# A change to a kernel

A Trainium2 kernel in Tile for eight cores. Each change is traced through the code before it is run; then its result is given, and at the end why.

## The inputs

From the reference program:

~~~python
kernel_name = 'mk_seq_postln_d1_jaxref_r4_ce2c85'
~~~

The reference program's inputs, by name, type and shape, before any split over the cores:

~~~text
L0_attn_x: bfloat16 [1, 4096, 256]
L0_attn_W_in: bfloat16 [1024, 256]
L0_attn_W_conv: bfloat16 [512, 1, 4]
L0_attn_b_conv: bfloat16 [512]
L0_attn_W_dt: bfloat16 [512, 512]
L0_attn_b_dt: bfloat16 [512]
L0_attn_W_B: bfloat16 [16, 512]
L0_attn_W_C: bfloat16 [16, 512]
L0_attn_A_log: bfloat16 [512, 16]
L0_attn_W_out: bfloat16 [256, 512]
L0_ffn_router_weight: bfloat16 [32, 256]
L0_ffn_e_score_bias: bfloat16 [32]
L0_ffn_gate_up_proj: bfloat16 [32, 256, 256]
L0_ffn_down_proj: bfloat16 [32, 256, 128]
L0_ffn_shared_gate_w: bfloat16 [256, 256]
L0_ffn_shared_up_w: bfloat16 [256, 256]
L0_ffn_shared_down_w: bfloat16 [256, 256]
~~~

## The kernel

This version passes the check below. Lines that stand in the diff are not repeated here, as marked.

~~~python
import numpy as np
from concourse import mybir
import concourse.bass as bass
F = mybir.dt.float32
B = mybir.dt.bfloat16
ALU = mybir.AluOpType
# ... lines 7 to 40 stand in the diff
        tc.sbuf_pool(name="w", bufs=1) as wp,
        tc.sbuf_pool(name="st", bufs=2) as st,
# ... lines 43 to 103 stand in the diff
            if ev[0] % 2:
                V.tensor_copy(dst, src)
            else:
# ... lines 107 to 124 stand in the diff
        for k in range(2):
            P.transpose(t[:, k, 0:12], xhm[:, 128 * k:128 * k + 128], ident[0:12, 0:12])
        evac(xT[:, :, :, 0:3], t[:, 0:2, 0:12].rearrange("p k (j m) -> p k j m", j=NJ))
        wcf = wp.tile([128, 4, 4], F, name="wcf")
        V.tensor_copy(wcf[:], wconv[:])
# ... lines 130 to 136 stand in the diff
            for c2 in range(2):
                for o in range(4):
# ... lines 139 to 161 stand in the diff
            for b2 in range(2):
                ps = pm.tile([128, 2, 256], F, name="xi_ps", tag="mm")
# ... lines 164 to 173 stand in the diff
                for q, xi in enumerate((xi_hi, xi_lo)):
                    for k in range(4):
                        P.matmul(ca[:, b, :], dg[:, b, k, :], xi[:, b, k:k + 128], start=False, stop=(q == 1 and k == 3))
            th = fr.tile([128, 4, 128], F, name="th")
            S.activation(th[:], ca[:], AF.Tanh, scale=0.5)
            u2 = fr.tile([128, 4, 128], F, name="u2")
            V.scalar_tensor_tensor(u2[:], th[:], 1.0, ca[:], ALU.add, ALU.mult)
# ... lines 181 to 314 stand in the diff
            mv = bk.tile([128, 2], F, name="bmv")
            V.bn_aggr(mv[:], stt[:])
            ve = bk.tile([128, 1], F, name="ve")
            V.tensor_scalar(ve[:], mv[:, 1:2], 1e-5, None, ALU.add)
# ... lines 319 to 332 stand in the diff
                for b in range(4):
                    P.matmul(op[:], gg[:, b, :], woutT[:, b, :], start=(n == 0), stop=(n == 7))
                    n += 1
            r = bk.tile([128, 256], F, name="r")
# ... lines 337 to 342 stand in the diff
            xth = bk.tile([128, 2, 128], B, name="xth")
            xtl = bk.tile([128, 2, 128], B, name="xtl")
            S.copy(xth[:], xtp[:])
            V.tensor_tensor(xtl[:], xtp[:], xth[:], ALU.subtract)
            lg = pm.tile([128, 32], F, name="lg", tag="mm")
            n = 0
            for xx in (xth, xtl):
# ... lines 350 to 355 stand in the diff
            V.tensor_scalar(nmx[:], mx[:], -1.0, None, ALU.mult)
            pe_ = bk.tile([128, 32], F, name="pe_")
            sm = bk.tile([128, 1], F, name="sm")
            S.activation(pe_[:], lg[:], AF.Exp, bias=nmx[:], accum_out=sm[:])
            rc = bk.tile([128, 1], F, name="rc")
            V.reciprocal(rc[:], sm[:])
            pn = bk.tile([128, 32], F, name="pn")
            V.tensor_scalar(pn[:], pe_[:], rc[:], None, ALU.mult)
            co = bk.tile([128, 32], F, name="co")
            V.tensor_tensor(co[:], pn[:], ebias[:], ALU.add)
            t8 = bk.tile([128, 8], F, name="t8")
            V.max(t8[:], co[:])
            ws = bk.tile([128, 32], F, name="ws")
            wsum = bk.tile([128, 1], F, name="wsum")
            V.scalar_tensor_tensor(ws[:], co[:], t8[:, 5:6], pn[:], ALU.is_ge, ALU.mult, accum_out=wsum[:])
            V.tensor_scalar(wsum[:], wsum[:], 1e-12, None, ALU.max)
            rw = bk.tile([128, 1], F, name="rw")
            V.reciprocal(rw[:], wsum[:])
            wb = bk.tile([128, 32], B, name="wb")
            V.tensor_scalar(wb[:], ws[:], rw[:], 0.5, ALU.mult, ALU.mult)
            wtp = pm.tile([32, 128], B, name="wtp", tag="mm")
# ... lines 377 to 431 stand in the diff
~~~

## The check

Each version is built for the chip and then run in the instruction-level simulator with its race detector on. The run must end, and the outputs must be finite and agree with the reference within bounds. A version can fail by a data race, a semaphore race, a deadlock, NaN or inf, wrong values, a read of memory that it has not written, or a refusal by the build. The simulator fills memory that was never written with NaN and refuses most reads of bytes that still belong to an earlier tile. Tile gives a tile its slot at its first write; tiles of one tag take their slots in the order in which the code first writes them, while other ready work may be reordered; a deadlock over slots is found when the kernel is built. The race detector takes semaphore waits and drains, with what follows from them, as order. Queue order serves between TensorE's matmuls and transposes, except in the row-tile case below; on another engine it does not order a compute instruction's write after an earlier compute instruction's read, whatever the distance. It also counts as data races, when nothing orders them, two engines on one PSUM bank and 32-partition quadrant, reads included; two matmuls from different row tiles of one tiling mode into one bank and quadrant; and two Pool instructions in which different Q7 cores both read or both write the same 16 partitions, the cores being counted from each operand's start partition. A wait on an engine's compute instruction covers its earlier compute instructions. Most reads of SBUF or PSUM bytes last written under another tensor's name are refused, padding included.

## Change 1, to the kernel above

~~~diff
--- before.py
+++ after.py
@@ -7,34 +7,40 @@
 AF = mybir.ActivationFunctionType
 GROUPS = [list(range(8))]
 NJ = 4
+ALL = ("core_a", "core_b", "hbm")
 def input_shard_spec():
-    return {}
+    return {"L0_ffn_gate_up_proj": (ALL, None, None), "L0_ffn_down_proj": (ALL, None, None)}
 def _consts():
     k = np.arange(128)
     ident = np.eye(128, dtype=np.float32)
-    m = np.arange(128)
-    sel = np.zeros((128, 8, 128), np.float32)
-    for g in range(8):
-        sel[:, g, :] = (k[:, None] % 64) == (8 * g + m[None, :] // 16)
-    selbc = np.zeros((128, 2, 128), np.float32)
-    selbc[:64, 0, :] = (k[:64, None] % 32) == (m[None, :] % 16)
-    selbc[:64, 1, :] = (k[:64, None] % 32) == (16 + m[None, :] % 16)
     ysel = np.zeros((128, 8, 64), np.float32)
     for g in range(8):
         ysel[:, g, :] = (8 * g + k[:, None] // 16) == np.arange(64)[None, :]
-    cb = np.concatenate([sel.reshape(128, -1), selbc.reshape(128, -1)], 1)
     mask = np.ones((8, 12), np.float32)
     mask[0, 0:3] = 0.0
-    return ident, cb, ysel.reshape(128, -1), mask
+    return ident, ysel.reshape(128, -1), mask
+def _weave(main, sides):
+    live = [[g, at, rate, 0.0] for g, at, rate in sides]
+    for i, _ in enumerate(main):
+        for s in live:
+            if i >= s[1] and s[0] is not None:
+                s[3] += s[2]
+                while s[3] >= 1.0 and s[0] is not None:
+                    s[3] -= 1.0
+                    if next(s[0], "end") == "end":
+                        s[0] = None
+    for s in live:
+        if s[0] is not None:
+            for _ in s[0]:
+                pass
 def kernel(tc, ins, outs):
     nc = tc.nc
     V, G, S, P, Y = nc.vector, nc.gpsimd, nc.scalar, nc.tensor, nc.sync
     I = {k.replace("L0_", ""): v for k, v in ins.items()}
     x = I["attn_x"]
     out = outs[0]
-    ident_c, cb_c, ysel_c, mask_c = _consts()
+    ident_c, ysel_c, mask_c = _consts()
     ident_d = nc.inline_tensor(ident_c, name="c_ident")
-    cb_d = nc.inline_tensor(cb_c, name="c_cb")
     ysel_d = nc.inline_tensor(ysel_c, name="c_ysel")
     mask_d = nc.inline_tensor(mask_c, name="c_mask")
     with (
@@ -43,61 +49,45 @@
         tc.sbuf_pool(name="fr", bufs=1) as fr,
         tc.sbuf_pool(name="sc", bufs=3) as sc,
         tc.sbuf_pool(name="bk", bufs=1) as bk,
-        tc.psum_pool(name="pbc", bufs=2) as pbc,
         tc.psum_pool(name="py", bufs=1) as py,
-        tc.psum_pool(name="pm", bufs=2) as pm,
-        tc.psum_pool(name="pa", bufs=1) as pa,
+        tc.psum_pool(name="pm", bufs=4) as pm,
+        tc.psum_pool(name="pa", bufs=2) as pa,
     ):
+        identf = wp.tile([128, 128], F, name="identf")
+        S.dma_start(out=identf[:], in_=ident_d[:])
+        win_n = st.tile([128, 4, 256], B, name="win_n", tag="gn", bufs=2)
+        wi = I["attn_W_in"][:, :].rearrange("(c p) h -> p c h", p=128)
+        S.dma_start(out=win_n[:], in_=wi[:, 0:4])
         pid = Y.partition_id()
         xn = wp.tile([128, NJ, 256], B, name="xn")
         x4 = x[0].rearrange("(j r p) h -> r p j h", j=NJ, r=8)
+        Y.dma_start(out=xn[:], in_=x4[bass.ds(pid, 1)].rearrange("a p j h -> (a p) j h"))
         xh = wp.tile([12, 256], B, name="xh")
-        Y.dma_start(out=xn[:], in_=x4[bass.ds(pid, 1)].rearrange("a p j h -> (a p) j h"))
         xf = x[0]
-        prev = ((pid + 7) % 8) * 128 + 125
-        Y.dma_start(out=xh[0:3, :], in_=xf[bass.ds(prev, 3), :])
-        for j in range(1, NJ):
-            Y.dma_start(out=xh[3 * j:3 * j + 3, :], in_=xf[bass.ds(pid * 128 + (1024 * j - 3), 3), :])
+        xm = xf.rearrange("(m i) h -> m i h", i=128)[:, 125:128, :]
+        Y.dma_start(out=xh[3:12, :].rearrange("(j i) h -> j i h", i=3), in_=xm[bass.ds(pid + 7, 3, 8)])
+        Y.dma_start(out=xh[0:3, :], in_=xf[bass.ds(((pid + 7) % 8) * 128 + 125, 3), :])
         mk = wp.tile([12, 1], F, name="mk")
         Y.dma_start(out=mk[:], in_=mask_d[bass.ds(pid, 1), :].rearrange("a p -> p a"))
-        ident = wp.tile([128, 128], B, name="ident")
-        G.dma_start(out=ident[:], in_=ident_d[:])
-        identf = wp.tile([128, 128], F, name="identf")
-        S.dma_start(out=identf[:], in_=ident_d[:])
-        win_n = st.tile([128, 8, 256], B, name="win_n", tag="gn", bufs=3)
-        S.dma_start(out=win_n[:], in_=I["attn_W_in"][:, :].rearrange("(c p) h -> p c h", p=128))
         wconv = wp.tile([128, 4, 4], B, name="wconv")
         S.dma_start(out=wconv[:], in_=I["attn_W_conv"][:, 0, :].rearrange("(b p) k -> p b k", p=128))
-        wdt_n = st.tile([128, 4, 512], B, name="wdt_n", tag="gn", bufs=3)
+        wdt_n = st.tile([128, 4, 512], B, name="wdt_n", tag="gn4", bufs=1)
         S.dma_start(out=wdt_n[:], in_=I["attn_W_dt"][:, :].rearrange("(c p) h -> p c h", p=128))
-        wbc_n = st.tile([64, 512], B, name="wbc_n", bufs=1)
-        for q in range(2):
-            Y.dma_start(out=wbc_n[32 * q:32 * q + 16, :], in_=I["attn_W_B"][:, :])
-            Y.dma_start(out=wbc_n[32 * q + 16:32 * q + 32, :], in_=I["attn_W_C"][:, :])
         brow = wp.tile([1, 2, 512], B, name="brow")
         Y.dma_start(out=brow[:, 0, :], in_=I["attn_b_conv"][:].unsqueeze(0))
         Y.dma_start(out=brow[:, 1, :], in_=I["attn_b_dt"][:].unsqueeze(0))
-        cb = wp.tile([128, 10, 128], B, name="cb")
-        G.dma_start(out=cb[:], in_=cb_d[:, :].rearrange("p (a m) -> p a m", m=128))
-        alog = wp.tile([128, 8], B, name="alog")
-        al = I["attn_A_log"][:, :].rearrange("(b s a d) n -> s d n b a", b=4, s=8, a=2)
-        for b_ in range(4):
-            for a_ in range(2):
-                Y.dma_start(out=alog[:, 2 * b_ + a_:2 * b_ + a_ + 1],
-                            in_=al[bass.ds(pid, 1), :, :, b_, a_].rearrange("s d n -> (s d n)").unsqueeze(1))
+        wbc_n = st.tile([32, 512], B, name="wbc_n", bufs=1)
+        Y.dma_start(out=wbc_n[0:16, :], in_=I["attn_W_B"][:, :])
+        Y.dma_start(out=wbc_n[16:32, :], in_=I["attn_W_C"][:, :])
+        alog = wp.tile([8, 128], B, name="alog")
+        al = I["attn_A_log"][:, :].flatten().rearrange("(b s a q) -> s b a q", b=4, s=8, a=2)
+        Y.dma_start(out=alog[:].rearrange("(b a) q -> b a q", a=2), in_=al[bass.ds(pid, 1)].rearrange("s b a q -> (s b) a q"))
+        winz_n = st.tile([128, 4, 256], B, name="winz_n", tag="gn", bufs=2)
+        Y.dma_start(out=winz_n[:], in_=wi[:, 4:8])
         ysel = wp.tile([128, 8, 64], F, name="ysel")
         S.dma_start(out=ysel[:], in_=ysel_d[:, :].rearrange("p (a m) -> p a m", m=64))
-        wout_n = st.tile([128, 2, 512], B, name="wout_n", tag="dn", bufs=3)
-        Y.dma_start(out=wout_n[:], in_=I["attn_W_out"][:, :].rearrange("(c p) h -> p c h", p=128))
-        rt_n = st.tile([32, 256], B, name="rt_n", bufs=1)
-        Y.dma_start(out=rt_n[:], in_=I["ffn_router_weight"][:, :])
-        ebias_b = wp.tile([128, 32], B, name="ebias_b")
-        Y.dma_start(out=ebias_b[:], in_=I["ffn_e_score_bias"][:].partition_broadcast(128))
-        sg_n = st.tile([128, 2, 2, 256], B, name="sg_n", tag="dn", bufs=3)
-        Y.dma_start(out=sg_n[:, 0], in_=I["ffn_shared_gate_w"][:, :].rearrange("(c p) h -> p c h", p=128))
-        Y.dma_start(out=sg_n[:, 1], in_=I["ffn_shared_up_w"][:, :].rearrange("(c p) h -> p c h", p=128))
-        sd_n = st.tile([128, 2, 256], B, name="sd_n", bufs=1)
-        Y.dma_start(out=sd_n[:], in_=I["ffn_shared_down_w"][:, :].rearrange("(c p) h -> p c h", p=128))
+        ident = wp.tile([128, 128], B, name="ident")
+        V.tensor_copy(ident[:], identf[:])
         ev = [0]
         def evac(dst, src):
             ev[0] += 1
@@ -107,18 +97,20 @@
                 S.copy(dst, src)
         def tbank():
             return pm.tile([128, 8, 128], B, name="tb", tag="mm")
-        winT = wp.tile([128, 2, 1024], B, name="winT")
-        for k in range(2):
-            t = tbank()
-            for c in range(8):
-                P.transpose(t[:, c, :], win_n[:, c, 128 * k:128 * k + 128], ident[:])
-            evac(winT[:, k, :].rearrange("p (c m) -> p c m", c=8), t[:])
+        winT = wp.tile([128, 2, 2, 512], B, name="winT")
+        def prep_win(half, src):
+            t = tbank()
+            for k in range(2):
+                for c in range(4):
+                    P.transpose(t[:, 4 * k + c, :], src[:, c, 128 * k:128 * k + 128], ident[:])
+            evac(winT[:, half].rearrange("p k (c m) -> p (k c) m", c=4), t[:])
         xT = wp.tile([128, 2, NJ, 131], B, name="xT")
         t = tbank()
         for j in range(NJ):
             for k in range(2):
                 P.transpose(t[:, 4 * k + j, :], xn[:, j, 128 * k:128 * k + 128], ident[:])
         evac(xT[:, :, :, 3:131], t[:].rearrange("p (k j) m -> p k j m", k=2))
+        prep_win(0, win_n)
         xhm = wp.tile([12, 256], B, name="xhm")
         V.tensor_scalar(xhm[:], xh[:], mk[:], None, ALU.mult)
         t = tbank()
@@ -130,7 +122,7 @@
         dg = wp.tile([128, 4, 4, 128], B, name="dg")
         for b in range(4):
             for k in range(4):
-                V.tensor_scalar(dg[:, b, k, :], ident[:], wcf[:, b, k:k + 1], None, ALU.mult)
+                (V if k < 2 else G).tensor_scalar(dg[:, b, k, :], ident[:], wcf[:, b, k:k + 1], None, ALU.mult)
         wdtT = wp.tile([128, 4, 512], B, name="wdtT")
         for cc in range(2):
             t = tbank()
@@ -139,23 +131,25 @@
                     ci = 2 * cc + c2
                     P.transpose(t[:, 4 * c2 + o, :], wdt_n[:, o, 128 * ci:128 * ci + 128], ident[:])
             evac(wdtT[:, 2 * cc:2 * cc + 2, :].rearrange("p c (o m) -> p (c o) m", o=4), t[:])
-        wbcT = wp.tile([128, 4, 64], B, name="wbcT")
+        wbcT = wp.tile([128, 4, 2, 8, 16], B, name="wbcT")
         t = tbank()
         for c in range(4):
-            P.transpose(t[:, c, 0:64], wbc_n[:, 128 * c:128 * c + 128], ident[0:64, 0:64])
-        evac(wbcT[:], t[:, 0:4, 0:64])
+            P.transpose(t[:, c, 0:32], wbc_n[:, 128 * c:128 * c + 128], ident[0:32, 0:32])
+        for i in range(2):
+            (V.tensor_copy if i else S.copy)(wbcT[:, :, i], t[:, 0:4, 16 * i:16 * i + 16].unsqueeze(2).to_broadcast([128, 4, 8, 16]))
         brow2 = wp.tile([1, 512], B, name="brow2")
         V.tensor_scalar(brow2[:], brow[:, 1, :], 2.0, None, ALU.mult)
         ones1 = wp.tile([1, 128], B, name="ones1")
         V.memset(ones1[:], 1.0)
-        aneg = wp.tile([128, 8], F, name="aneg")
-        S.activation(aneg[:], alog[:], AF.Exp)
-        V.tensor_scalar(aneg[:], aneg[:], -1.0, None, ALU.mult)
-        ebias = wp.tile([128, 32], F, name="ebias")
-        V.tensor_copy(ebias[:], ebias_b[:])
         mhalf = wp.tile([128, 1], F, name="mhalf")
         V.memset(mhalf[:], -0.5)
-        recvs, bcs, szs = [], [], []
+        aneg = wp.tile([128, 8], F, name="aneg")
+        t = tbank()
+        P.transpose(t[:, 0, 0:8], alog[:], ident[0:8, 0:8])
+        S.activation(aneg[:], t[:, 0, 0:8], AF.Exp)
+        V.tensor_scalar(aneg[:], aneg[:], -1.0, None, ALU.mult)
+        prep_win(1, winz_n)
+        recvs, bcs = [], []
         def front(j):
             xi_hi = fr.tile([128, 4, 131], B, name="xi_hi")
             xi_lo = fr.tile([128, 4, 131], B, name="xi_lo")
@@ -164,10 +158,11 @@
                 for b in range(2):
                     bb = 2 * b2 + b
                     for k in range(2):
-                        P.matmul(ps[:, b, 0:131], winT[:, k, 128 * bb:128 * bb + 128], xT[:, k, j, :],
+                        P.matmul(ps[:, b, 0:131], winT[:, 0, k, 128 * bb:128 * bb + 128], xT[:, k, j, :],
                                  start=(k == 0), stop=(k == 1))
                 S.copy(xi_hi[:, 2 * b2:2 * b2 + 2, :], ps[:, :, 0:131])
                 V.tensor_tensor(xi_lo[:, 2 * b2:2 * b2 + 2, :], ps[:, :, 0:131], xi_hi[:, 2 * b2:2 * b2 + 2, :], ALU.subtract)
+            yield
             ca = pm.tile([128, 4, 128], F, name="ca", tag="mm")
             for b in range(4):
                 P.matmul(ca[:, b, :], brow[:, 0, 128 * b:128 * b + 128], ones1[:], start=True, stop=False)
@@ -181,134 +176,138 @@
             uh = fr.tile([128, 4, 128], B, name="uh")
             ul = fr.tile([128, 4, 128], B, name="ul")
             V.tensor_copy(uh[:], u2[:])
-            G.tensor_tensor(ul[:], u2[:], uh[:], ALU.subtract)
+            V.tensor_tensor(ul[:], u2[:], uh[:], ALU.subtract)
+            yield
             dtp = pm.tile([128, 4, 128], F, name="dtp", tag="mm")
             for b in range(4):
                 P.matmul(dtp[:, b, :], brow2[:, 128 * b:128 * b + 128], ones1[:], start=True, stop=False)
                 for q, uu in enumerate((uh, ul)):
                     for c in range(4):
                         P.matmul(dtp[:, b, :], wdtT[:, c, 128 * b:128 * b + 128], uu[:, c, :], start=False, stop=(q == 1 and c == 3))
-            bcp = pm.tile([64, 128], F, name="bcp", tag="mm")
-            for q, uu in enumerate((uh, ul)):
-                for c in range(4):
-                    P.matmul(bcp[:], wbcT[:, c, :], uu[:, c, :], start=(q == 0 and c == 0), stop=(q == 1 and c == 3))
-            bch = fr.tile([64, 128], B, name="bch")
-            bcm = fr.tile([64, 128], B, name="bcm", bufs=2)
-            S.copy(bch[:], bcp[:])
-            V.tensor_copy(bcm[0:32, :], bch[0:32, :])
-            V.tensor_tensor(bcm[32:64, :], bcp[32:64, :], bch[32:64, :], ALU.subtract)
-            dt = fr.tile([128, 4, 128], F, name="dt")
-            S.activation(dt[:], dtp[:], AF.Softplus, scale=0.5)
-            w = fr.tile([128, 4, 128], F, name="w")
-            V.scalar_tensor_tensor(w[:], u2[:], 0.125, dt[:], ALU.mult, ALU.mult)
-            pay = fr.tile([128, 2, 4, 2, 128], B, name="pay", bufs=1)
-            S.copy(pay[:, 0, :, 0, :], dt[:])
-            V.tensor_copy(pay[:, 0, :, 1, :], w[:])
-            G.tensor_tensor(pay[:, 1, :, 0, :], dt[:], pay[:, 0, :, 0, :], ALU.subtract)
-            G.tensor_tensor(pay[:, 1, :, 1, :], w[:], pay[:, 0, :, 1, :], ALU.subtract)
-            recv = fr.tile([128, 8, 256], B, name="recv", bufs=2)
-            bce = fr.tile([64, 8, 128], B, name="bce", bufs=2)
+            bcp = pm.tile([128, 2, 128], F, name="bcp", tag="mm")
+            for i in range(2):
+                for q, uu in enumerate((uh, ul)):
+                    for c in range(4):
+                        P.matmul(bcp[:, i, :], wbcT[:, c, i].rearrange("p d n -> p (d n)"), uu[:, c, :], start=(q == 0 and c == 0), stop=(q == 1 and c == 3))
+            pay = fr.tile([128, 4, 2, 128], F, name="pay")
+            S.activation(pay[:, :, 0, :], dtp[:], AF.Softplus, scale=0.5)
+            V.scalar_tensor_tensor(pay[:, :, 1, :], u2[:], 0.125, pay[:, :, 0, :], ALU.mult, ALU.mult)
+            bcm = fr.tile([128, 2, 128], F, name="bcm")
+            S.copy(bcm[:], bcp[:])
+            recv = fr.tile([64, 8, 256], F, name="recv", bufs=2)
+            bce = fr.tile([128, 8, 256], F, name="bce", bufs=2)
             with tc.collective(replica_groups=GROUPS, shared_outs=[recv[:], bce[:]], sems=2) as cc:
                 s0, s1 = cc.sems
-                n1 = cc.remote_dma_broadcast_einops(bce[:], bcm[:], remote_sem=s1, repeat="R p f -> S p R f")
                 n0 = cc.remote_dma_broadcast_einops(
-                    recv[:], pay[:].rearrange("p q b k f -> p q b (k f)"), remote_sem=s0,
-                    rearrange="R (S p) q b f -> S (q b p) R f")
+                    recv[:], pay[:].rearrange("p b k f -> p b (k f)"), remote_sem=s0,
+                    rearrange="R (S p) b f -> S (b p) R f")
+                n1 = cc.remote_dma_broadcast_einops(bce[:], bcm[:].rearrange("p i f -> p (i f)"), remote_sem=s1, repeat="R p f -> S p R f")
+                cc.wait_inc(s0, n0, acquire=[recv[:]])
                 cc.wait_inc(s1, n1, acquire=[bce[:]])
-                cc.wait_inc(s0, n0, acquire=[recv[:]])
-            zp = pm.tile([128, 4, 128], F, name="zp", tag="mm")
-            for b in range(4):
-                for k in range(2):
-                    P.matmul(zp[:, b, :], winT[:, k, 512 + 128 * b:512 + 128 * b + 128], xT[:, k, j, 3:131], start=(k == 0), stop=(k == 1))
-            tz = fr.tile([128, 4, 128], F, name="tz", tag="th")
-            S.activation(tz[:], zp[:], AF.Tanh, scale=0.5)
-            sz = fr.tile([128, 4, 128], F, name="sz", bufs=3)
-            V.scalar_tensor_tensor(sz[:], tz[:], 1.0, zp[:], ALU.add, ALU.mult)
             recvs.append(recv)
             bcs.append(bce)
-            szs.append(sz)
-        hprev = [None] * 8
+            yield
+        hl = [wp.tile([128, 8], F, name=f"hl{i}") for i in range(2)]
         yrs = []
         def scan(j):
-            recv, bce = recvs[j], bcs[j]
+            bce = bcs[j][:].rearrange("p r (k f) -> p r k f", k=2)
             ysb = sc.tile([64, 8, 128], F, name="ysb", bufs=1)
-            for hf in range(2):
-                BC = []
-                for i in range(2):
-                    ps = pbc.tile([128, 512], F, name="bc_ps", tag="dt")
-                    P.matmul(ps[:], cb[0:64, 8 + i, :], bce[:, 4 * hf:4 * hf + 4, :], start=True, stop=True)
-                    s_ = sc.tile([128, 512], F, name=f"bc{i}", bufs=2)
-                    S.copy(s_[:], ps[:])
-                    BC.append(s_)
-                yp = py.tile([64, 512], F, name="yp")
-                for g in range(8):
-                    dps = pbc.tile([128, 512], F, name="dps", tag="dt")
-                    P.matmul(dps[:], cb[:, g, :], recv[:, 4 * hf:4 * hf + 4, 0:128], start=True, stop=True)
-                    wps = pbc.tile([128, 512], F, name="wps", tag="wt")
-                    P.matmul(wps[:], cb[:, g, :], recv[:, 4 * hf:4 * hf + 4, 128:256], start=True, stop=True)
+            yps = [py.tile([64, 512], F, name=f"yp{hf}") for hf in range(2)]
+            for g in range(8):
+                init = hl[(j + 1) % 2][:, g:g + 1] if j else 0.0
+                for hf in range(2):
+                    rr = slice(4 * hf, 4 * hf + 4)
+                    dw = sc.tile([128, 4, 2, 128], F, name="dw", bufs=4)
+                    Y.dma_start(out=dw[:].rearrange("p r k f -> p (r k f)"),
+                                in_=recvs[j][8 * g:8 * g + 8, rr, :].rearrange("p r f -> p (r f)").unsqueeze(1).to_broadcast([8, 16, 1024]))
                     dA = sc.tile([128, 512], F, name="dA")
-                    S.activation(dA[:], dps[:], AF.Exp, scale=aneg[:, g:g + 1])
+                    S.activation(dA[:].rearrange("p (r f) -> p r f", r=4), dw[:, :, 0, :], AF.Exp, scale=aneg[:, g:g + 1])
                     dBu = sc.tile([128, 512], F, name="dBu", bufs=2)
-                    V.tensor_tensor(dBu[:], wps[:], BC[0][:], ALU.mult)
-                    h = sc.tile([128, 512], F, name="h", bufs=9)
-                    init = 0.0 if hprev[g] is None else hprev[g][:, 511:512]
+                    V.tensor_tensor(dBu[:].rearrange("p (r f) -> p r f", r=4), dw[:, :, 1, :], bce[:, rr, 0, :], ALU.mult)
+                    h = sc.tile([128, 512], F, name="h", bufs=3)
                     V.tensor_tensor_scan(h[:], dA[:], dBu[:], init, ALU.mult, ALU.add)
-                    hprev[g] = h
+                    init = h[:, 511:512]
                     hC = sc.tile([128, 512], F, name="hC", bufs=2)
-                    G.tensor_tensor(hC[:], h[:], BC[1][:], ALU.mult)
-                    P.matmul(yp[:], ysel[:, g, :], hC[:], start=(g == 0), stop=(g == 7))
-                S.copy(ysb[:, 4 * hf:4 * hf + 4, :], yp[:].rearrange("p (r f) -> p r f", r=4))
+                    G.tensor_tensor(hC[:].rearrange("p (r f) -> p r f", r=4), h[:].rearrange("p (r f) -> p r f", r=4), bce[:, rr, 1, :], ALU.mult)
+                    P.matmul(yps[hf][:], ysel[:, g, :], hC[:], start=(g == 0), stop=(g == 7))
+                    if hf and j < NJ - 1:
+                        G.tensor_copy(hl[j % 2][:, g:g + 1], h[:, 511:512])
+                    if hf and g == 7:
+                        for q in range(2):
+                            S.copy(ysb[:, 4 * q:4 * q + 4, :], yps[q][:].rearrange("p (r f) -> p r f", r=4))
+                    yield
             yr = bk.tile([128, 4, 128], F, name="yr", bufs=2)
             with tc.collective(replica_groups=GROUPS, shared_outs=[yr[:]], sems=1) as cc:
                 (s0,) = cc.sems
                 n0 = cc.remote_dma_broadcast_einops(yr[:], ysb[:], remote_sem=s0, rearrange="R (b p) S f -> S (R p) b f", sizes={"p": 16})
                 cc.wait_inc(s0, n0, acquire=[yr[:]])
             yrs.append(yr)
-        guT = wp.tile([128, 34, 2, 2, 128], B, name="guT")
-        dnT = wp.tile([128, 34, 256], B, name="dnT")
+        wall = wp.tile([128, 32, 768], B, name="wall")
+        wsh = wp.tile([128, 2, 768], B, name="wsh")
         woutT = wp.tile([128, 4, 256], B, name="woutT")
         rT = wp.tile([128, 2, 32], B, name="rT")
+        ebias = wp.tile([128, 32], F, name="ebias")
         def prep_moe():
+            gn = st.tile([128, 4, 2, 256], B, name="gn", tag="gn4", bufs=1)
+            Y.dma_start(out=gn[:], in_=I["ffn_gate_up_proj"][:, :, :].rearrange("e (c p) h -> p e c h", p=128))
+            dn = st.tile([128, 4, 2, 128], B, name="dn", tag="gn", bufs=2)
+            Y.dma_start(out=dn[:], in_=I["ffn_down_proj"][:, :, :].rearrange("e (c p) i -> p e c i", p=128))
+            own = st.tile([128, 4, 768], B, name="own", bufs=1)
+            yield
+            for e2 in range(2):
+                t = tbank()
+                for e in range(2):
+                    for c in range(2):
+                        for k in range(2):
+                            P.transpose(t[:, 4 * e + 2 * c + k, :], gn[:, 2 * e2 + e, c, 128 * k:128 * k + 128], ident[:])
+                S.copy(own[:, 2 * e2:2 * e2 + 2, 0:512], t[:].rearrange("p (e q) m -> p e (q m)", e=2))
+                yield
+            t = tbank()
+            for e in range(4):
+                for c in range(2):
+                    P.transpose(t[:, 2 * e + c, :], dn[:, e, c, :], ident[:])
+            S.copy(own[:, :, 512:768], t[:].rearrange("p (e q) m -> p e (q m)", e=4))
+            with tc.collective(replica_groups=GROUPS, shared_outs=[wall[:]], sems=1) as cc:
+                (s0,) = cc.sems
+                n0 = cc.remote_dma_broadcast_einops(wall[:].rearrange("p (r e) m -> p r (e m)", r=8), own[:].rearrange("p e m -> p (e m)"),
+                                                    remote_sem=s0, repeat="R p f -> S p R f")
+                cc.wait_inc(s0, n0, acquire=[wall[:]])
+            yield
+            wout_n = st.tile([128, 2, 512], B, name="wout_n", tag="gn", bufs=2)
+            Y.dma_start(out=wout_n[:], in_=I["attn_W_out"][:, :].rearrange("(c p) h -> p c h", p=128))
+            rt_n = st.tile([32, 256], B, name="rt_n", bufs=1)
+            Y.dma_start(out=rt_n[:], in_=I["ffn_router_weight"][:, :])
+            ebias_b = st.tile([128, 32], B, name="ebias_b", bufs=1)
+            Y.dma_start(out=ebias_b[:], in_=I["ffn_e_score_bias"][:].partition_broadcast(128))
+            sg_n = st.tile([128, 2, 2, 256], B, name="sg_n", tag="gn4", bufs=1)
+            Y.dma_start(out=sg_n[:, 0], in_=I["ffn_shared_gate_w"][:, :].rearrange("(c p) h -> p c h", p=128))
+            Y.dma_start(out=sg_n[:, 1], in_=I["ffn_shared_up_w"][:, :].rearrange("(c p) h -> p c h", p=128))
+            sd_n = st.tile([128, 2, 256], B, name="sd_n", tag="wbc_n", bufs=1)
+            Y.dma_start(out=sd_n[:], in_=I["ffn_shared_down_w"][:, :].rearrange("(c p) h -> p c h", p=128))
+            yield
             t = tbank()
             for b in range(4):
                 for c in range(2):
                     P.transpose(t[:, 2 * b + c, :], wout_n[:, c, 128 * b:128 * b + 128], ident[:])
-            evac(woutT[:].rearrange("p b (c m) -> p (b c) m", c=2), t[:])
+            S.copy(woutT[:].rearrange("p b (c m) -> p (b c) m", c=2), t[:])
             t = tbank()
             for k in range(2):
                 P.transpose(t[:, k, 0:32], rt_n[:, 128 * k:128 * k + 128], ident[0:32, 0:32])
-            evac(rT[:], t[:, 0:2, 0:32])
-            gup = I["ffn_gate_up_proj"][:, :, :].rearrange("e (c p) h -> p e c h", p=128)
-            dnp = I["ffn_down_proj"][:, :, :].rearrange("e (c p) i -> p e c i", p=128)
-            for q in range(8):
-                gn = st.tile([128, 4, 2, 256], B, name="gn", tag="gn", bufs=3)
-                Y.dma_start(out=gn[:], in_=gup[:, 4 * q:4 * q + 4])
-                dn = st.tile([128, 4, 2, 128], B, name="dn", tag="dn", bufs=3)
-                S.dma_start(out=dn[:], in_=dnp[:, 4 * q:4 * q + 4])
-                for e2 in range(2):
-                    t = tbank()
-                    for e in range(2):
-                        for c in range(2):
-                            for k in range(2):
-                                P.transpose(t[:, 4 * e + 2 * c + k, :], gn[:, 2 * e2 + e, c, 128 * k:128 * k + 128], ident[:])
-                    e0 = 4 * q + 2 * e2
-                    evac(guT[:, e0:e0 + 2].rearrange("p e c k m -> p (e c k) m"), t[:])
-                t = tbank()
-                for e in range(4):
-                    for c in range(2):
-                        P.transpose(t[:, 2 * e + c, :], dn[:, e, c, :], ident[:])
-                evac(dnT[:, 4 * q:4 * q + 4, :].rearrange("p e (c m) -> p (e c) m", c=2), t[:])
+            S.copy(rT[:], t[:, 0:2, 0:32])
+            V.tensor_copy(ebias[:], ebias_b[:])
+            yield
             t = tbank()
             for i in range(2):
                 for c in range(2):
                     for k in range(2):
                         P.transpose(t[:, 4 * i + 2 * c + k, :], sg_n[:, c, i, 128 * k:128 * k + 128], ident[:])
-            evac(guT[:, 32:34].rearrange("p e c k m -> p (e c k) m"), t[:])
+            S.copy(wsh[:, :, 0:512], t[:].rearrange("p (e q) m -> p e (q m)", e=2))
             t = tbank()
             for i in range(2):
                 for c in range(2):
                     P.transpose(t[:, 2 * i + c, :], sd_n[:, c, 128 * i:128 * i + 128], ident[:])
-            evac(dnT[:, 32:34, :].rearrange("p e (c m) -> p (e c) m", c=2), t[:, 0:4, :])
+            S.copy(wsh[:, :, 512:768], t[:, 0:4, :].rearrange("p (e q) m -> p e (q m)", e=2))
+            yield
         def layernorm(r, o):
             stt = bk.tile([128, 6], F, name="bst")
             V.bn_stats(stt[:], r[:])
@@ -319,14 +318,26 @@
             rs = bk.tile([128, 1], F, name="rs")
             G.tensor_tensor(rs[:], ve[:], mhalf[:], ALU.pow)
             V.tensor_scalar(o[:], r[:], mv[:, 0:1], rs[:], ALU.subtract, ALU.mult)
+        wdram = [nc.dram_tensor(f"wdram{j}", [32, 128], B) for j in range(NJ)]
         def back(j):
-            yr, sz = yrs[j], szs[j]
-            g2 = bk.tile([128, 4, 128], F, name="g2")
+            last = j == NJ - 1
+            zp = pm.tile([128, 4, 128], F, name="zp", tag="mm")
+            for b in range(4):
+                for k in range(2):
+                    P.matmul(zp[:, b, :], winT[:, 1, k, 128 * b:128 * b + 128], xT[:, k, j, 3:131], start=(k == 0), stop=(k == 1))
+            tz = bk.tile([128, 4, 128], F, name="tz")
+            S.activation(tz[:], zp[:], AF.Tanh, scale=0.5)
+            sz = bk.tile([128, 4, 128], F, name="sz", bufs=1)
+            V.scalar_tensor_tensor(sz[:], tz[:], 1.0, zp[:], ALU.add, ALU.mult)
+            yield
+            yr = yrs[j]
+            g2 = bk.tile([128, 4, 128], F, name="g2", tag="tz")
             V.tensor_tensor(g2[:], yr[:], sz[:], ALU.mult)
             gh = bk.tile([128, 4, 128], B, name="gh")
             gl = bk.tile([128, 4, 128], B, name="gl")
             V.tensor_copy(gh[:], g2[:])
             V.tensor_tensor(gl[:], g2[:], gh[:], ALU.subtract)
+            yield
             op = pa.tile([128, 256], F, name="op", tag="acc")
             n = 0
             for gg in (gh, gl):
@@ -337,6 +348,7 @@
             V.scalar_tensor_tensor(r[:], op[:], 0.5, xn[:, j, :], ALU.mult, ALU.add)
             x1 = bk.tile([128, 256], F, name="x1", bufs=2)
             layernorm(r, x1)
+            yield
             xtp = pm.tile([128, 2, 128], F, name="xtp", tag="mm")
             for k in range(2):
                 P.transpose(xtp[:, k, :], x1[:, 128 * k:128 * k + 128], identf[:])
@@ -350,6 +362,7 @@
                 for k in range(2):
                     P.matmul(lg[:], xx[:, k, :], rT[:, k, :], start=(n == 0), stop=(n == 3))
                     n += 1
+            yield
             mx = bk.tile([128, 1], F, name="mx")
             V.reduce_max(mx[:], lg[:], axis=mybir.AxisListType.X)
             nmx = bk.tile([128, 1], F, name="nmx")
@@ -377,55 +390,51 @@
             P.transpose(wtp[:], wb[:], ident[:])
             wt = bk.tile([32, 128], B, name="wt")
             V.tensor_copy(wt[:], wtp[:])
+            wbc = st.tile([128, 32, 128], B, name="wbc", tag="own", bufs=1)
+            Y.dma_start(out=wdram[j][:], in_=wt[:])
+            Y.dma_start(out=wbc[:].rearrange("p e t -> p (e t)"), in_=wdram[j][:].flatten().partition_broadcast(128))
+            yield
             acc = pa.tile([128, 256], F, name="acc", tag="acc")
-            for q in range(9):
+            for q in (8, 0, 1, 2, 3, 4, 5, 6, 7):
                 ne = 4 if q < 8 else 2
-                if q < 8:
-                    wp_ = pm.tile([128, 4, 128], F, name="wp_", tag="mm")
-                    for e in range(4):
-                        P.matmul(wp_[:, e, :], ident[0:32, 4 * q + e:4 * q + e + 1].to_broadcast([32, 128]), wt[:], start=True, stop=True)
-                    wbc = bk.tile([128, 4, 128], B, name="wbc", bufs=2)
-                    S.copy(wbc[:], wp_[:])
+                W = wall[:, 4 * q:4 * q + 4] if q < 8 else wsh
                 gp = pm.tile([128, 4, 128], F, name="gp", tag="mm")
                 up = pm.tile([128, 4, 128], F, name="up", tag="mm")
                 for c, pt in enumerate((gp, up)):
                     for e in range(ne):
                         for k in range(2):
-                            P.matmul(pt[:, e, :], guT[:, 4 * q + e, c, k, :],
-                                     xth[:, k, :], start=(k == 0), stop=(k == 1))
+                            o_ = 256 * c + 128 * k
+                            P.matmul(pt[:, e, :], W[:, e, o_:o_ + 128], xth[:, k, :], start=(k == 0), stop=(k == 1))
                 tg = bk.tile([128, 4, 128], B, name="tg", bufs=2)
                 S.activation(tg[:, 0:ne], gp[:, 0:ne], AF.Tanh, scale=0.5)
                 t1 = bk.tile([128, 4, 128], B, name="t1", bufs=2)
                 V.scalar_tensor_tensor(t1[:, 0:ne], tg[:, 0:ne], 1.0, gp[:, 0:ne], ALU.add, ALU.mult)
                 t2 = bk.tile([128, 4, 128], B, name="t2", bufs=2)
                 if q < 8:
-                    V.tensor_tensor(t2[:], up[:], wbc[:], ALU.mult)
+                    V.tensor_tensor(t2[:], up[:], wbc[:, 4 * q:4 * q + 4], ALU.mult)
                 else:
                     V.tensor_scalar(t2[:, 0:ne], up[:, 0:ne], 0.5, None, ALU.mult)
                 hm = bk.tile([128, 4, 128], B, name="hm", bufs=2)
-                V.tensor_tensor(hm[:, 0:ne], t1[:, 0:ne], t2[:, 0:ne], ALU.mult)
+                (V if last else G).tensor_tensor(hm[:, 0:ne], t1[:, 0:ne], t2[:, 0:ne], ALU.mult)
                 for e in range(ne):
-                    P.matmul(acc[:], hm[:, e, :], dnT[:, 4 * q + e, :], start=(q == 0 and e == 0), stop=(q == 8 and e == 1))
-            r2 = bk.tile([128, 256], F, name="r2")
+                    P.matmul(acc[:], hm[:, e, :], W[:, e, 512:768], start=(q == 8 and e == 0), stop=(q == 7 and e == 3))
+                yield
+            r2 = bk.tile([128, 256], F, name="r2", tag="r")
             V.tensor_tensor(r2[:], acc[:], x1[:], ALU.add)
             o = bk.tile([128, 256], B, name="o")
             layernorm(r2, o)
-            og = bk.tile([128, 8, 256], B, name="og")
+            og = st.tile([128, 8, 256], B, name="og", tag="gn4", bufs=1)
             with tc.collective(replica_groups=GROUPS, shared_outs=[og[:]], sems=1) as cc:
                 (s0,) = cc.sems
                 n0 = cc.remote_dma_broadcast_einops(og[:], o[:], remote_sem=s0, repeat="R p f -> S p R f")
                 cc.wait_inc(s0, n0, acquire=[og[:]])
             Y.dma_start(out=out[0, 1024 * j:1024 * j + 1024, :].rearrange("(r p) h -> p r h", r=8), in_=og[:])
-        front(0)
-        front(1)
-        scan(0)
-        prep_moe()
-        front(2)
-        scan(1)
-        back(0)
-        front(3)
-        scan(2)
-        back(1)
-        scan(3)
-        back(2)
-        back(3)
+            yield
+        for _ in front(0):
+            pass
+        _weave(scan(0), [(front(1), 4, 0.4), (prep_moe(), 1, 0.7)])
+        _weave(scan(1), [(back(0), 2, 1.1), (front(2), 1, 0.5)])
+        _weave(scan(2), [(back(1), 2, 1.1), (front(3), 1, 0.5)])
+        _weave(scan(3), [(back(2), 2, 1.1)])
+        for _ in back(3):
+            pass
~~~

### Trace

1. Hunks, in order.
 - Shard spec and constants: both expert weights now have dim 0 split over cores; `cb` is gone, `_weave` is new.
 - Pools: `pbc` removed, `pm` 2→4, `pa` 1→2.
 - Loads: `ident` is copied from `identf`; `xh` loads merged; `alog` becomes [8,128]; `wbc_n` becomes [32,512]; tags `gn` (2 slots) and `gn4` (1 slot).
 - Prep: `winT` split in halves; `wbcT` replicated over d; `aneg` via a transpose.
 - front: float32 `pay`/`bcm`, `recv` [64,8,256], `bce` [128,8,256].
 - scan: `dw` filled by replicating DMA, carry kept in `hl`, two `yp` banks.
 - prep_moe: each core prepares four experts and broadcasts them into `wall`.
 - back: z projection moved here; router weights replicated through `wdram`; q order starts with 8; slots shared (`tz`, `r`, `own`, `gn4`).

2. PSUM. `yp0` and `yp1` in `py` take 2 banks, `pm` 4, `pa` 2: 8 of 8. Each tile is at most 2 KiB (`tbank` 8*128*2 = 2048; `bcp` 1024). It fits exactly.

3. SBUF bytes per partition.
 - `wp`: `wall` 49152; `winT`, `dg`, `wdtT` 12288; `xn`, `brow`, `ysel`, `wbcT`, `woutT` 10240; `xT` 2096; `wsh` 3072; the rest about 3784. About 80632.
 - `st`: 4096 + 4096 + 1024 + 8192 (`own`/`wbc`) + 512 + 64 = 17984.
 - `fr`: 2096 + 4096 + 2048 + 4096 + 1024 + 16384 + 16384 = 46128.
 - `sc`: 4096 + 16384 + 6144 + 4096 + 6144 + 4096 = 40960.
 - `bk`: about 24000.
 The sum is about 209700. The Trainium skill's page on SBUF gives about 208 KiB usable, 212992. About 3.2 KiB remain; rounding the scalar tiles to 32 bytes costs only some hundreds. It fits, narrowly.

4. `xh`. `xm[bass.ds(pid + 7, 3, 8)]` picks blocks pid+7, pid+15, pid+23, rows 125..127, equal to the old `pid * 128 + 1024 * j - 3`. For pid 7 the last block is 30 of 32. Rows 0:3 are loaded separately, and pid 0's are zeroed by the mask. Values agree.
 Does the destination address properly? `xh[3:12, :].rearrange("(j i) h -> j i h", i=3)` has dim 1 stepping whole partitions, and `alog[:].rearrange("(b a) q -> b a q", a=2)` too. The Trainium skill's DMA page warns that an SBUF-side later dim stepping partitions mis-addresses, except for a destination walked through a DGE shape register. Both destinations are dense, so (3 rows,3),(1 row,3) folds to one step over 9 partitions and (2 rows,4),(1 row,2) to one over 8. Whether the builder folds them is not printed. This stays an open risk.

5. `alog` order. Flattened index (b s a q) with q = 16d+n gives row 2b+a; `P.transpose(t[:, 0, 0:8], alog[:], ident[0:8, 0:8])` puts 16d+n on partitions and 2b+a on columns. That equals the old layout, and `aneg[:, g:g + 1]` has g = 2b+a.

6. Exchange layout. `"R (S p) b f -> S (b p) R f"` with p=16 gives partition 16b+p, p = 8a+d; rows `8 * g:8 * g + 8` are d=0..7 for g = 2b+a. The DMA's source [8,16,1024] repeats each row 16 times, so `dw` partition is 16d+n, matching `aneg`. The source leads with its partition dim and repeats by a zero step, and a source may repeat. The destination [128,1024] has 131072 elements, as has the source; the ranks differ, and whether the builder asks for equal shapes is not printed.

7. B and C. `wbcT[:, c, i]` holds 8 copies of 16 columns, so `bcp[:, i, :]` partition 16d+n is B_n or C_n. Two groups share the bank; i=0 finishes before i=1 starts, and `start` clears bits, not data. Scalar and Vector both read the transpose bank for `wbcT`; Tile serialises two engines on one bank of a tensor. `bce` viewed as `p r (k f)` gives k=0 B, k=1 C.

8. Carry. For j=0, hf=0 init is 0.0; hf=1 uses the preceding `h[:, 511:512]`, kept by the tile dependence on 3 buffers. At hf=1 `G.tensor_copy(hl[j % 2]...)` writes column g. j=1 reads `hl[0]` and writes `hl[1]`; j=2 reads `hl[1]` and rewrites `hl[0]` after j=1's reads; j=3 reads `hl[0]`. Each column is written before it is read. The names `hl0`/`hl1` and `yp0`/`yp1` give distinct tags.

9. Accumulation of `yps`. Each hf has its own bank, start at g=0 and stop at g=7; interleaving across banks clears nothing of the other. `ysb` is copied after both stops: at hf=1, g=7 the hf=0 matmul was issued one trip before, and the copy depends on it.

10. Can slots form a cycle? `gn4`: `wdt_n`, `gn`, `sg_n`, `og`(0..3); each is last read in code before the next is written. `gn`: `win_n` and `winz_n` are live together in its 2 slots; `dn` and `wout_n` are each written after the last read of the tile before. `own` ends at its broadcast in scan(0)'s weave, which finishes prep_moe before back(0) writes `wbc`. `lg` stays live across one yield; its release at `S.activation(pe_[:], lg[:]...)` needs no later `mm` slot, and three others rotate. `tz`→`g2` and `r`→`r2` follow the last read of the former. No cycle is seen.

11. Collectives. Every core traces the same order. `recv`/`bce` have 2 slots: front(2) runs inside scan(1), after all of scan(0), and `shared_outs` names the targets. `cc.wait_inc` acquires both before the scan reads them. `yr`(2) reuses `yr`(0)'s slot after back(0) was drained in scan(1).

12. Experts. `t[:, 4 * e + 2 * c + k, :]` lands at `own` column 256c+128k, the read `o_`. Down blocks land at 512+128c. Rank r's four fill `wall` rows 4r..4r+3, read as `4 * q`. This needs the shard order of `ALL` to equal `partition_id`; the printed lines do not show that mapping. Shared experts use `wsh`, written with indices of the same form.

13. `acc` order 8,0,...,7: `start=(q == 8 and e == 0)` is the first matmul, `stop=(q == 7 and e == 3)` the last. `op` and `acc` have separate banks from `pa`.

14. `wdram[j]`: written from `wt`, then read by `partition_broadcast(128)`. Is the read ordered? The Trainium skill says queue order does not order two DMAs. Both name the same tensor and Tile traces accesses, so a semaphore is expected; whether it tracks a plain `nc.dram_tensor` is not shown. A tensor per j removes any reuse hazard. The layout e*128+t matches `wbc`.

15. Operand legality. Pool's moved work (`dg`, `hm`, `hl`) is all SBUF and starts at partition 0. `t1`, `t2`, `sz` each have one PSUM input. Bf16 transposes write even, unit-step runs. The moved `ebias` has no reader before its new writer, and the removed `szs` and `cb` have no readers left.

16. Weighing. No printed line yields a certain fault: layouts, carries, accumulation and slots close. Open are the partition-split DMA destinations, the tracking of `wdram`, the shard mapping and the tight SBUF. The riskiest new access is the `wdram` read-back, closed by Tile's dependence on the same tensor in `in_=wdram[j][:]`. The forecast is a pass, with a data race there or stray bytes from `xh` as the likeliest alternatives.

Verdict before the run: it passes the check (chance of passing: 68 in 100).

### Result

The version read memory that it had not written, or went out of bounds.

~~~text
concourse.bass_interp.WorkerFailure: Worker process crashed during simulation: 1 (exit code 1), 2 (exit code 1), 3 (exit code 1), 4 (exit code 1), 5 (exit code 1), 6 (exit code 1), 7 (exit code 1), 8 (exit code 1)
Worker 1 raised ValueError: xh_126: access pattern [[768, 3], [1, 768]] at element offset 768, with 2-byte elements, spans bytes [0, 1536) of each partition, counted from the tensor's first byte there, but the tensor's bytes there are [0, 512). On trn2 a run past the end does not wrap into the next partition: it lands on whatever is allocated after the tensor in the same one. Keep the access inside the tensor, or allocate one tensor that covers the whole range
(The other workers' errors are in this exception's `raised`, and on stderr.)
~~~

## Trying a fix

Step 4 left the partition-split destinations open; the message settles the first. `xh[3:12, :].rearrange("(j i) h -> j i h", i=3)` puts the three rows i in a later dim, and these join h: `[[768, 3], [1, 768]]` at offset 768. Only dim 0 selects partitions, so each run covers 768*2 = 1536 bytes where an `xh` row owns 256*2 = 512. The line `Y.dma_start(out=xh[3:12, :]...` set this off. The `alog` load has the same slip: its view becomes runs of 2*128 elements, 512 bytes against a row's 256. A repair has to put every destination row in dim 0. The source blocks of `xh` lie 1024 rows apart and cannot join into one dim, so one DMA per block is the sure form; for `alog`, one per b.

~~~diff
--- before.py
+++ after.py
@@ -65,6 +65,6 @@
         xh = wp.tile([12, 256], B, name="xh")
         xf = x[0]
-        xm = xf.rearrange("(m i) h -> m i h", i=128)[:, 125:128, :]
-        Y.dma_start(out=xh[3:12, :].rearrange("(j i) h -> j i h", i=3), in_=xm[bass.ds(pid + 7, 3, 8)])
+        for j in range(1, NJ):
+            Y.dma_start(out=xh[3 * j:3 * j + 3, :], in_=xf[bass.ds(pid * 128 + (1024 * j - 3), 3), :])
         Y.dma_start(out=xh[0:3, :], in_=xf[bass.ds(((pid + 7) % 8) * 128 + 125, 3), :])
         mk = wp.tile([12, 1], F, name="mk")
@@ -82,5 +82,6 @@
         alog = wp.tile([8, 128], B, name="alog")
         al = I["attn_A_log"][:, :].flatten().rearrange("(b s a q) -> s b a q", b=4, s=8, a=2)
-        Y.dma_start(out=alog[:].rearrange("(b a) q -> b a q", a=2), in_=al[bass.ds(pid, 1)].rearrange("s b a q -> (s b) a q"))
+        for b_ in range(4):
+            Y.dma_start(out=alog[2 * b_:2 * b_ + 2, :], in_=al[bass.ds(pid, 1), b_, :, :].rearrange("s a q -> (s a) q"))
         winz_n = st.tile([128, 4, 256], B, name="winz_n", tag="gn", bufs=2)
         Y.dma_start(out=winz_n[:], in_=wi[:, 4:8])
~~~

Each destination is now a plain row slice, three rows of 512 bytes or two of 256, so no run leaves its partition. The three `xh` loads are those of the passing kernel, and the four `alog` loads keep row 2b+a. No tile grows; five more DMAs are issued. The run stopped very early, so later faults may have been hidden: the replicating `dw` load, the `wdram` read-back, the shard order and the reuse of shared slots by peers. These weigh more than the patch itself. Chance of passing: 73 in 100.

The patched version passed the check.

The patched version was not run on a chip. The patch cures the fault by splitting the transfers, adds no wait, and gives up the merged `xh` load and the single `alog` load. The `alog` hunk was not tested alone. "A repair has to put every destination row in dim 0" is too strong: an `xh` tile with i on its free axis would also keep each run inside its row.

## Why change 1 failed

The rule is the one that step 4 cites, and the message enforces it: an SBUF-side DMA pattern takes its partition from dim 0 only. Before the change each `xh` load wrote a plain slice of three rows, and each `alog` load one column, so no later dim stepped partitions.

A chip would go wrong too: by the page that step 4 cites, such data were measured on trn2 to land in unrelated bytes, and rows 4, 5, 7, 8, 10 and 11 would never be written.

The trace in hindsight. Step 4 reached the right line and the right warning, then discounted them to an open risk: "Both destinations are dense, so (3 rows,3),(1 row,3) folds to one step over 9 partitions". By the warning it cites, the destination alone settles this: the partition comes from dim 0 only, and i is a later dim. In the source `xm[bass.ds(pid + 7, 3, 8)]`, j steps eight blocks of 128 rows, so j cannot merge with i on that side. The pair contiguous on both sides is i and h. The view as written breaks the cited rule.

The same check covers `alog`: b steps 2048 source elements, while a and q are contiguous. That second failure is likely, but no run showed it; the patched version has removed the form.

Step 16 said that no printed line yields a certain fault, and the printed `xh` load did. It called the `wdram` read-back the riskiest new access and named stray bytes from `xh` only as one alternative to a pass. The patched version keeps that read-back and passes, so it was not the fault.

To carry over. When a change merges DMAs by viewing SBUF rows as `(j i) h -> j i h`, check that every later dim stays inside one partition's row.
